# A change to a kernel

A Trainium2 kernel in raw Bass. Each change is traced through the code before it is run; then its result is given, and at the end why.

## The inputs

From the reference program:

~~~python
kernel_name = 'mk_prb_d1_jaxref_r8_cb12b9'
~~~

The reference program's inputs, by name, type and shape:

~~~text
L0_attn_x: float32 [2, 1024, 128]
L0_attn_wq: float32 [128, 1024]
L0_attn_wk_down: float32 [128, 64]
L0_attn_wv_down: float32 [128, 64]
L0_attn_wk_up: float32 [32, 128]
L0_attn_wv_up: float32 [32, 128]
L0_attn_wo: float32 [1024, 128]
L0_ffn_Wqkv: float32 [6, 128, 3072]
L0_ffn_q_scale: float32 [6, 64]
L0_ffn_k_scale: float32 [6, 64]
L0_ffn_Wo: float32 [6, 1024, 128]
L0_ffn_ln_g: float32 [6, 128]
L0_ffn_ln_b: float32 [6, 128]
L0_ffn_W1: float32 [6, 128, 682]
L0_ffn_b1: float32 [6, 682]
L0_ffn_W2: float32 [6, 341, 128]
L0_ffn_b2: float32 [6, 128]
~~~

## The kernel

This version passes the check below. Parts that the changes do not touch are left out, as marked.

~~~python
from contextlib import ExitStack
import numpy as np
import concourse.bass as bass
from concourse import mybir
F32 = mybir.dt.float32
ALU = mybir.AluOpType
ACT = mybir.ActivationFunctionType
AXX = mybir.AxisListType.X
P = 128
B, T, D = 2, 1024, 128
NT = T // P
TILES = B * NT
# ... lines 13 to 15 left out
DEPTH, LH, LD, WIN = 6, 16, 64, 32
HALF = LD // 2
NG = LH // 4
NP = LH // 2
NW = P // WIN
QK_SCALE = 8.0
FF = int(D * 4 * 2 / 3)
FJ = [(0, 128), (128, 128), (256, FF - 256)]
CH = 512
NC = B * T // CH
CR = 8
NEG = -1.0e30
C_ID, C_CEN, C_CAUS, C_ONE, C_CAP, C_MEAN = 0, 128, 256, 384, 416, 416 + 64 * NT
C_N = C_MEAN + 1
(V_QA, V_QB, V_KA, V_KB, V_G, V_B, V_B1A, V_B1G, V_B2) = 0, 1, 2, 3, 4, 5, 6, 9, 12
V_N = 13
def shape_constants():
# ... lines 33 to 37 left out
    c[:, C_CAUS:C_CAUS + P] = np.where(i[None, :] <= i[:, None], 3.0e38, NEG)
# ... lines 39 to 41 left out
    for n in range(NT):
        ok = inside & ((i[:, None] >= WIN) | (k >= WIN)) if n == 0 else inside
        c[:, C_CAP + 64 * n:C_CAP + 64 * (n + 1)] = np.where(ok, 3.0e38, NEG)
# ... lines 45 to 56 left out
def build(nc, x, wq, wkd, wvd, wku, wvuT, wo, wqkv, lwo, w1, w2, par, cst_d, tab_d, out):
    ctx = ExitStack()
    with ctx:
# ... lines 60 to 64 left out
        parv = sb("parv", [P, V_N])
        scales = sb("scales", [P, 4])
        Wqkv = sb("Wqkv", [P, 3 * LH * LD])
        Wo = sb("Wo", [P, NP, D])
        W1 = sb("W1", [P, 2 * FF])
        W2 = sb("W2", [P, 3, D])
        tabs = sb("tabs", [P, 2, 2, 2, T])
        ident = cst[:, C_ID:C_ID + P]
# ... lines 73 to 76 left out
        X = sb("X", [P, B, T + 1])
# ... lines 78 to 80 left out
        kd = [arena[:, 4096 * i:4096 * (i + 1)].rearrange("p (j h t) -> p j h t", j=2 * NG, h=4)
# ... lines 82 to 84 left out
        vs = sb("vs", [P, 2, LH * LD])
        xs = sb("xs", [P, 2, P])
        qr = sb("qr", [P, 2 * NG, P])
        kr = sb("kr", [P, 2 * NG, P])
        sq = sb("sq", [P, 2, CH])
        swp = sb("swp", [P, 2, CH])
        ssc = sb("ssc", [P, 2 * P])
        rs = sb("rs", [P, 4, 2 * LH])
        rke = sb("rke", [P, NG, 4, HALF])
        rq8 = sb("rq8", [P, LH])
        prob = sb("prob", [P, 2, LH * 64])
        nmax = sb("nmax", [P, LH])
        den = sb("den", [P, LH])
        ptile = sb("ptile", [P, NP, P])
        osb = sb("osb", [P, LH, LD])
        otile = sb("otile", [P, NP, P])
        fs = sb("fs", [P, CH])
        xc = sb("xc", [P, CH])
        fsq = sb("fsq", [P, CH])
# ... lines 104 to 115 stand in the diff
        gpt = arena[:, 6144:10240].rearrange("p (h k t) -> p h k t", h=REP, k=NT)
        gwo = arena[:, 10240:11264].rearrange("p (h n) -> p h n", h=GH)
        gkl = arena[0:LAT, 11264:12288]
# ... lines 119 to 127 left out
        gst = ssc
        banks = ctx.enter_context(nc.psum_tensor("banks", [P, 8 * 512], F32))
        def bk(i):
            return banks[:, 512 * i:512 * i + 512]
        def two(i):
            return banks[:, 512 * i:512 * i + 1024]
        scores_ps = two(3).rearrange("p (h k) -> p h k", h=LH)
        outputs_ps = two(5).rearrange("p (h d) -> p h d", h=LH)
        counted = {
            "pe": ("ln_xT wvo_mm lq_mm lk_mm lkk_mm lvl_mm ls_mm lt_mm ly_mm lo_mm v_mm u_mm ss_mm qs_mm ssT_mm "
                   "rkb_mm s_mm pt_mm pv_mm ot_mm wo_mm f_mu f_rb f_var f_a f_g f_out_mm fin_mm").split(),
            "act": ("xs_cp x_init wvo_cp lx_cp lq_cp lkl_cp lvl_cp ls_exp lt_cp ly_cp v_cp u_sq s_exp pt_cp ot_cp ss_cp qs_cp rk_cp f_re f_xc "
                   "f_sq f_gl").split(),
            "dve": ("lo_add st_bn st_ag st_eps ln_x ls_cap ls_max ls_neg ls_rec ls_nrm u_c u_s rs_0 rs_n rs_f ss_cl rqT_cp k_nrm "
                   "s_cap s_max s_sum s_inv o_nrm wo_add zeroed_v f_cp f_eps f_xn f_aff f_h x_new "
# ... lines 143 to 146 left out
        def credit(eng, name):
            for n in counted[name]:
                eng.sem_inc(s[n], CR)
        c_in, w_in, ffw_in, qkvw_in, tab_in = (sem(n) for n in ("c_in", "w_in", "ffw_in", "qkvw_in", "tab_in"))
# ... lines 151 to 173 stand in the diff
        def groups(i):
            return (i + 4) // 4
        def done_groups(j):
# ... lines 177 to 179 left out
        def _(sp):
# ... lines 181 to 205 left out
            sp.wait_ge(s["zeroed_v"], CR + 1)
            with sp.Fori(0, DEPTH) as layer:
                sp.wait_ge(s["x_new"], CR + layer * NC + NC)
# ... lines 209 to 215 stand in the diff
                        sp.wait_ge(s["k_nrm"], CR + G * 2 + 2)
                        for h in range(4):
                            sp.dma_start(kd[par_][32 * h:32 * h + 32, :, h, :], kr[32 * h:32 * h + 32, :, :]).then_inc(kd_in[par_], 16)
                        sp.wait_ge(s["pv_mm"], CR + G - 1)
                        sp.wait_ge(s["v_cp"], CR + G * 2 + 2)
                        for o in range(2):
                            r = 64 * o
                            src = vs[:, par_, 512 * o:512 * (o + 1)]
                            prev = vs[:, 1 - par_, 512 * o:512 * (o + 1)]
                            for w in range(NW):
                                sp.dma_start(vd[par_][r + 32:r + 64, w, o, :], src[32 * w:32 * w + 32, :]).then_inc(vd_in[par_], 16)
                                before = src[32 * w - 32:32 * w, :] if w else prev[96:128, :]
                                sp.dma_start(vd[par_][r:r + 32, w, o, :], before).then_inc(vd_in[par_], 16)
                slots(sp, layer, slot)
# ... lines 230 to 241 left out
        def _(pool):
            credit(pool, "pool")
            pool.memset(X[:, :, 0:1], 0.0).then_inc(s["zeroed"], 1)
# ... lines 245 to 247 left out
            def scale_tables(layer):
                pool.wait_ge(tab_in, layer * 144 + 144)
                for kind in range(2):
                    for fn in range(2):
                        for hf in range(2):
                            v = 2 * kind + hf
                            pool.tensor_tensor(tabs[:, kind, fn, hf, :], tabs[:, kind, fn, hf, :],
                                               scales[:, v:v + 1].to_broadcast([P, T]), ALU.mult).then_inc(s["tab_sc"], 1)
# ... lines 256 to 258 left out
            pool.wait_ge(s["lq_mm"], CR + B * KV * 8)
            pool.memset(ssc[:, :], 0.0).then_inc(s["zeroed"], 1)
# ... lines 261 to 267 stand in the diff
                        pool.wait_ge(s["u_s"], CR + G * 4 + u + 1)
                        dst = kr[:, 4 * u:4 * u + 4, :] if u < 2 else qr[:, 4 * (u - 2):4 * (u - 2) + 4, :]
                        pool.tensor_tensor(dst, dst, swp[:, u % 2, :].rearrange("p (j t) -> p j t", j=4),
                                           ALU.add).then_inc(s["u_rot"], 1)
                    if a:
                        add(0)
                        add(1)
                    if b:
                        sm3 = prob[:, 1 - par_, :].rearrange("p (i h k) -> p i h k", i=2, h=LH // 2)
                        for i in range(2):
                            pool.wait_ge(s["s_max"], CR + G * 2 - 1 + i)
                            m = nmax[:, 8 * i:8 * i + 8].rearrange("p (h o) -> p h o", o=1).to_broadcast([P, LH // 2, 64])
                            pool.tensor_tensor(sm3[:, i, :, :], sm3[:, i, :, :], m, ALU.subtract).then_inc(s["s_sub"], 1)
                        pool.wait_ge(s["rqT_cp"], CR + G)
                        for i in range(2):
                            pool.wait_ge(s["s_sub"], CR + G * 2 - 1 + i)
                            r = rq8[:, 8 * i:8 * i + 8].rearrange("p (h o) -> p h o", o=1).to_broadcast([P, LH // 2, 64])
                            pool.tensor_tensor(sm3[:, i, :, :], sm3[:, i, :, :], r, ALU.mult).then_inc(s["s_rq"], 1)
                    if a:
                        add(2)
                        add(3)
                slots(pool, layer, slot)
                scale_tables(layer + 1)
        @block.scalar
        def _(act):
            credit(act, "act")
            for g4 in range(TILES // 4):
                act.wait_ge(s["ln_xT"], CR + g4 + 1)
                b, t0 = divmod(4 * g4, NT)
                ins = act.activation(X[:, b, 1 + P * t0:1 + P * (t0 + 4)], bk(g4 % 2), ACT.Copy)
# ... lines 298 to 300 left out
            with act.Fori(0, B * KV) as it:
# ... lines 302 to 316 left out
                def exps(j):
# ... lines 318 to 321 left out
                    act.activation(gp[:, j % 2, 0:n], two(2 * (j % 2))[:, 0:n], ACT.Exp, bias=gst[:, 8 + j % 2:9 + j % 2],
# ... lines 323 to 347 left out
            def shift(layer, n, par_):
                act.wait_ge(s["x_new"], CR + layer * NC + n // 4 + 1)
                act.wait_ge(s["u_mm"], CR + (layer * TILES + n) * 4 - 4)
# ... lines 351 to 357 stand in the diff
                        square(G, 0)
                        square(G, 1)
                    if c:
                        for i in range(2):
# ... lines 362 to 367 stand in the diff
                        act.wait_ge(s["rs_n"], CR + (layer * (TILES + 1) + n + 1) * 11)
                        act.activation(rke[:, :, :, :].rearrange("p g h r -> p (g h) r"),
                                       rs[:, 2, LH:2 * LH].rearrange("p (h o) -> p h o", o=1).to_broadcast([P, LH, HALF]),
                                       ACT.Copy).then_inc(s["rk_cp"], 1)
                        act.wait_ge(vd_in[1 - par_], CR + (GK + par_) * 256)
                        for i in range(2):
                            act.wait_ge(s["v_mm"], CR + G * 2 + i + 1)
                            act.activation(vs[:, par_, 512 * i:512 * (i + 1)], bk(i), ACT.Copy).then_inc(s["v_cp"], 1)
                        if more:
                            shift(layer, n + 1, 1 - par_)
                        square(G, 2)
# ... lines 379 to 392 stand in the diff
                        act.wait_ge(s["qs_mm"], CR + G * 2 + u - 1)
                    else:
                        act.wait_ge(s["ss_mm"], CR + G * 2 + u - 1)
                    act.activation(sq[:, u % 2, :], bk(u % 2), ACT.Square).then_inc(s["u_sq"], 1)
                def ln_square(c):
                    F = layer * NC + c
                    act.wait_ge(s["f_mu"], CR + F + 1)
                    act.wait_ge(s["f_xn"], CR + F)
# ... lines 401 to 420 stand in the diff
                        ln_square(c + 2)
        @block.vector
        def _(dve):
            credit(dve, "dve")
            def rsqrt(w, n, name, count):
                x, h, y, q = (w[:, k, 0:n] for k in range(4))
                dve.tensor_scalar(h, x, -0.5, None, ALU.mult).then_inc(s[name], 1)
                dve.tensor_scalar(y.bitcast(mybir.dt.int32), x.bitcast(mybir.dt.int32), -0.5, float(0x5F3759DF),
                                  ALU.mult, ALU.add).then_inc(s[name], 1)
                for k in range(3):
                    dve.wait_ge(s[name], count + 3 * k + 2)
                    dve.tensor_tensor(q, y, y, ALU.mult).then_inc(s[name], 1)
                    dve.wait_ge(s[name], count + 3 * k + 3)
                    dve.tensor_tensor(q, q, h, ALU.mult).then_inc(s[name], 1)
                    dve.wait_ge(s[name], count + 3 * k + 4)
                    dve.scalar_tensor_tensor(y, q, 1.5, y, ALU.add, ALU.mult).then_inc(s[name], 1)
                dve.wait_ge(s[name], count + 11)
# ... lines 438 to 446 left out
            dve.tensor_scalar(rs[:, 0, 0:TILES], ag[:, :, 1], 1e-5, None, ALU.add).then_inc(s["st_eps"], 1)
            dve.wait_ge(s["st_eps"], CR + 1)
            rsqrt(rs, TILES, "rs_0", CR)
            xln = prob[:, :, :].rearrange("p a (t d) -> p (a t) d", d=D)
            for t in range(TILES):
                dve.tensor_scalar(xln[:, t, :], res[:, t, :], ag[:, t, 0:1], rs[:, 2, t:t + 1], ALU.subtract, ALU.mult)\
                   .then_inc(s["ln_x"], 1)
            dve.wait_ge(s["x_init"], CR + TILES // 4)
            dve.sem_inc(s["x_new"], NC)
            def add_out(it, i):
# ... lines 457 to 459 left out
                dve.tensor_tensor(r, bk(7)[:, 0:D], r, ALU.add).then_inc(s["lo_add"], 1)
# ... lines 461 to 492 left out
            with dve.Fori(0, DEPTH) as layer:
                dve.wait_ge(s["tab_sc"], CR + layer * 8 + 8)
                def rotate(G, GK, n, par_, u):
# ... lines 496 to 498 left out
                    if u < 2:
                        dve.wait_ge(kd_in[1 - par_], CR + (GK + par_) * 64)
                        dst = kr[:, 4 * u:4 * u + 4, :]
# ... lines 502 to 508 left out
                    dve.wait_ge(s["u_rot"], CR + G * 4 + u - 1)
                    sw = swp[:, u % 2, :].rearrange("p (g a t) -> p g a t", g=2, a=2)[:, :, ::-1, :]
# ... lines 511 to 517 stand in the diff
                    if a:
                        rotate(G, GK, n, par_, 0)
                        rotate(G, GK, n, par_, 1)
                    if d:
                        dve.wait_ge(s["wo_mm"], CR + G - 2)
                        at = column(n - 3) + 1
                        dve.tensor_tensor(X1f[:, bass.ds(at, P)], bk(7)[:, 0:P], Xf[:, bass.ds(at, P)], ALU.add)\
                           .then_inc(s["wo_add"], 1)
                    if c:
                        dve.wait_ge(s["s_exp"], CR + G - 1)
# ... lines 528 to 540 stand in the diff
                        dve.wait_ge(s["s_rq"], CR + G * 2 - 2)
                        dve.tensor_scalar(rq8[:, :], rs[:, 2, 0:LH], QK_SCALE, None, ALU.mult).then_inc(s["rqT_cp"], 1)
                        cap = cst[:, bass.ds(((n - 1) % NT) * 64 + C_CAP, 64)]
                        dve.wait_ge(s["pt_mm"], CR + G * 2 - 4)
                        for i in range(2):
                            dve.wait_ge(s["s_mm"], CR + G * 2 - 1 + i)
                            dve.tensor_tensor(sm3[:, i, :, :], bk(3 + i).rearrange("p (h k) -> p h k", h=LH // 2),
                                              cap.rearrange("p (o k) -> p o k", o=1).to_broadcast([P, LH // 2, 64]),
# ... lines 549 to 553 left out
                    if a:
                        dve.wait_ge(s["rkb_mm"], CR + G + 1)
                        dve.wait_ge(s["u_rot"], CR + G * 4 + 2)
                        rk = bk(2).rearrange("p (g o t) -> p g o t", g=NG, o=1)
                        for i in range(2):
                            k4 = kr[:, 4 * i:4 * i + 4, :].rearrange("p (g a) t -> p g a t", g=2)
                            dve.tensor_tensor(k4, rk[:, 2 * i:2 * i + 2, :, :].to_broadcast([P, 2, 2, P]), k4, ALU.mult)\
                               .then_inc(s["k_nrm"], 1)
                    if c:
                        dve.wait_ge(s["pv_mm"], CR + G - 1)
                        dve.wait_ge(s["s_inv"], CR + G - 1)
                        dve.tensor_tensor(osb[:, :, :], outputs_ps,
                                          den[:, :].rearrange("p (h o) -> p h o", o=1).to_broadcast([P, LH, LD]),
                                          ALU.mult).then_inc(s["o_nrm"], 1)
# ... lines 568 to 573 stand in the diff
                    dve.wait_ge(s["wo_add"], CR + layer * TILES + (c + 1) * CH // P)
                    dve.wait_ge(s["f_mu"], CR + F)
                    dve.tensor_copy(fs[0:64, :], X1[0:64, b, 1 + t0:1 + t0 + CH]).then_inc(s["f_cp"], 1)
                    dve.tensor_copy(fs[64:128, :], X1[64:128, b, t0:t0 + CH]).then_inc(s["f_cp"], 1)
                def variance(c):
# ... lines 579 to 587 stand in the diff
                    dve.tensor_tensor(xn[:, :], rstd_ps(c), xc[:, :], ALU.mult).then_inc(s["f_xn"], 1)
                    dve.wait_ge(s["f_xn"], CR + F + 1)
                    dve.tensor_scalar(xn[:, :], xn[:, :], parv[:, V_G:V_G + 1], parv[:, V_B:V_B + 1], ALU.mult, ALU.add)\
                       .then_inc(s["f_aff"], 1)
                def gated(c, j):
                    F = layer * NC + c
                    m = FJ[j][1]
                    dve.wait_ge(s["f_a"], CR + F * 3 + j + 1)
                    dve.wait_ge(s["f_gl"], CR + F * 3 + j + 1)
# ... lines 597 to 629 stand in the diff
                dve.tensor_tensor(r4, bk(g4 % 2).rearrange("p (t d) -> p t d", t=4), r4, ALU.add).then_inc(s["fin_add"], 1)
        @block.tensor
        def _(pe):
            credit(pe, "pe")
            def mm(o, l, r, start=True, stop=True):
                return pe.matmul(o, l, r, start=start, stop=stop)
            pe.wait_ge(c_in, 16)
            xln = prob[:, :, :].rearrange("p a (t d) -> p (a t) d", d=D)
            for g4 in range(TILES // 4):
# ... lines 639 to 641 left out
                for k in range(4):
                    ins = pe.transpose(bk(g4 % 2)[:, P * k:P * k + P], xln[:, 4 * g4 + k, :], ident)
                ins.then_inc(s["ln_xT"], 1)
            pe.wait_ge(lat_w, 48)
            for kv in range(KV):
                for h in range(REP):
                    ins = mm(bk(2)[32 * h:32 * h + 32, D * kv:D * kv + D], gwvu, gwo[:, kv * REP + h, :])
                ins.then_inc(s["wvo_mm"], 1)
            with pe.Fori(0, B * KV) as it:
# ... lines 651 to 654 left out
                for i in range(8):
                    if i >= 2:
                        pe.wait_ge(s["lq_cp"], CR + it * 8 + i - 1)
                    mm(bk(i % 2), gwq[:, P * (i // 2):P * (i // 2) + P], gx[:, 512 * (i % 2):512 * (i % 2) + 512])\
                        .then_inc(s["lq_mm"], 1)
                for i in range(2):
                    ins = mm(bk(2 + i)[0:LAT, :], gwk, gx[:, 512 * i:512 * (i + 1)])
# ... lines 662 to 664 left out
                for i in range(2):
                    ins = mm(bk(4 + i), gwku, gkl[:, 512 * i:512 * (i + 1)])
                ins.then_inc(s["lkk_mm"], 1)
                pe.wait_ge(s["ly_cp"], CR + it * NT)
                for t in range(NT):
                    ins = mm(bk(6)[:, LAT * t:LAT * t + LAT], gx[:, P * t:P * t + P], gwv)
# ... lines 671 to 673 left out
                def scores(j):
# ... lines 675 to 678 left out
                    for k in range(0, n, 512):
                        w = min(512, n - k)
                        ins = mm(two(2 * (j % 2))[:, k:k + w], gq[:, h, P * i:P * i + P], gk[:, k:k + w])
                    ins.then_inc(s["ls_mm"], 1)
                def finish(j):
                    i, h = bodies[j]
                    pe.wait_ge(s["ls_nrm"], CR + it * len(bodies) + j + 1)
                    for g in range(groups(i)):
                        k = done_groups(j) + g
                        if k >= 2:
                            pe.wait_ge(s["lt_cp"], CR + it * NTR + k - 1)
                        for q in range(min(4, i + 1 - 4 * g)):
                            kb = 4 * g + q
                            ins = pe.transpose(bk(4 + k % 2)[:, P * q:P * q + P], gp[:, j % 2, P * kb:P * kb + P], ident)
                        ins.then_inc(s["lt_mm"], 1)
                def outputs(i):
# ... lines 695 to 697 left out
                    for kb in range(i + 1):
                        for hh in range(REP):
                            ins = mm(bk(6)[32 * hh:32 * hh + 32, 256:256 + P], gvl[:, kb, :], gpt[:, hh, kb, :],
                                     kb == 0, kb == i)
                    ins.then_inc(s["ly_mm"], 1)
                def project(i):
                    pe.wait_ge(s["ly_cp"], CR + it * NT + i + 1)
                    pe.wait_ge(s["lo_add"], CR + it * NT + i)
                    mm(bk(7)[:, 0:D], gy, gvo[:, bass.ds(it % KV, 1), :].rearrange("p a n -> p (a n)")).then_inc(s["lo_mm"], 1)
                scores(0)
                scores(1)
                for j in range(len(bodies)):
# ... lines 710 to 714 left out
                    finish(j)
# ... lines 716 to 721 left out
            with pe.Fori(0, DEPTH) as layer:
                def unit(G, par_, u):
# ... lines 724 to 727 left out
                    first = (2 * NG if u < 2 else 0) + 4 * (u % 2)
                    for j in range(4):
                        w = Wqkv[:, (first + j) * P:(first + j + 1) * P]
                        ins = mm(bk(u % 2)[:, P * j:P * j + P], w, xs[:, par_, :])
                    ins.then_inc(s["u_mm"], 1)
                def square_sums(G, u, into, name):
                    pe.wait_ge(s["u_sq"], CR + G * 4 + u + 1)
                    for gg in range(2):
                        g = 2 * (u % 2) + gg
                        for a_ in range(2):
                            ins = mm(into[32 * g:32 * g + 32, :], ones4,
                                     sq[:, u % 2, P * (2 * gg + a_):P * (2 * gg + a_ + 1)], a_ == 0, a_ == 1)
                    ins.then_inc(s[name], 1)
                def score_half(q, i):
                    for g in range(2 * i, 2 * i + 2):
                        half = bk(3 + i)[:, 256 * (g % 2):256 * (g % 2) + 256].rearrange("p (h k) -> p h k", h=4)
                        for a_ in range(2):
                            j = 2 * g + a_
                            for w in range(NW):
                                o = half[32 * w:32 * w + 32, :, :]
                                l = qr[:, j, 32 * w:32 * w + 32]
                                if w:
                                    ins = mm(o, l, kd[q][:, j, :, 32 * w - 32:32 * w + 32], a_ == 0, a_ == 1)
                                else:
                                    pe.matmul(o[:, :, 0:32], l, kd[1 - q][:, j, :, 96:128], start=a_ == 0,
                                              stop=a_ == 1, skip_group_check=True)
# ... lines 754 to 760 stand in the diff
                        pe.wait_ge(s["xs_cp"], CR + G * 2 + 2)
                        unit(G, par_, 0)
                        unit(G, par_, 1)
                    if d:
                        pe.wait_ge(s["ot_cp"], CR + (G - 2) * 2)
                        for k in range(NP):
                            ins = mm(bk(7)[:, 0:P], Wo[:, k, :], otile[:, k, :], k == 0, k == NP - 1)
                        ins.then_inc(s["wo_mm"], 1)
                    if c:
                        pe.wait_ge(s["s_exp"], CR + G - 1)
                        pe.wait_ge(s["ot_cp"], CR + G * 2 - 4)
                        for i in range(2):
                            for k in range(4):
# ... lines 774 to 779 stand in the diff
                        square_sums(G, 1, bk(2)[:, P:2 * P], "ss_mm")
                    if b:
                        pe.wait_ge(kd_in[1 - par_], CR + (GK + par_) * 64)
                        pe.wait_ge(s["u_rot"], CR + G * 4)
                        pe.wait_ge(s["s_cap"], CR + G * 2 - 2)
# ... lines 785 to 794 stand in the diff
                        for i in range(2):
                            pe.wait_ge(s["u_s"], CR + G * 4 + 1 + i)
                            mm(bk(i), xs[:, par_, :], Wqkv[:, 2048 + 512 * i:2048 + 512 * (i + 1)]).then_inc(s["v_mm"], 1)
                        pe.wait_ge(s["rk_cp"], CR + G + 1)
                        for g in range(NG):
                            ins = pe.transpose(bk(2)[:, P * g:P * g + P], rke[:, g, :, :].rearrange("p h r -> p (h r)"), ident)
                        ins.then_inc(s["rkb_mm"], 1)
                    if c:
                        pe.wait_ge(vd_in[par_], CR + GK * 256)
                        for i in range(2):
                            pe.wait_ge(s["pt_cp"], CR + (G - 2) * 2 + i + 1)
                            for k in range(4):
                                for w in range(NW):
                                    pr = 4 * i + k
                                    rhs = vd[par_][:, w, :, 64 * pr:64 * pr + 64]
                                    ins = mm(bk(5 + i)[32 * w:32 * w + 32, P * k:P * k + P].rearrange("p (o d) -> p o d", o=2),
                                             ptile[:, pr, 32 * w:32 * w + 32], rhs)
                        ins.then_inc(s["pv_mm"], 1)
                    if a:
                        unit(G, par_, 2)
# ... lines 815 to 820 stand in the diff
                    for i in range(2):
                        if a and i:
                            square_sums(G, 3, bk(7)[:, 0:P], "qs_mm")
                            pe.wait_ge(s["qs_cp"], CR + G + 1)
                        if c:
                            for k in range(4):
                                pr = 4 * i + k
# ... lines 828 to 833 stand in the diff
                    pe.wait_ge(s["f_cp"], CR + F * 2 + 2)
                    if c == 0:
                        pe.wait_ge(s["u_s"], CR + (layer + 1) * TILES * 4)
                    else:
                        pe.wait_ge(s["f_sq"], CR + F)
                    mm(centred_ps(c), centre, fs[:, :]).then_inc(s["f_mu"], 1)
                def var(c):
                    F = layer * NC + c
                    pe.wait_ge(s["f_sq"], CR + F + 1)
                    pe.wait_ge(s["f_xn"], CR + F)
                    for k in range(4):
                        ins = mm(rstd_ps(c)[:, k:k + 1], fsq[:, P * k:P * k + P], meanw)
                    ins.then_inc(s["f_var"], 1)
                def rstd_rows(c):
                    F = layer * NC + c
                    pe.wait_ge(s["f_re"], CR + F + 1)
                    for k in range(4):
                        ins = pe.transpose(rstd_ps(c)[:, P * k:P * k + P], fre[:, k, :], ident)
                    ins.then_inc(s["f_rb"], 1)
                def up(c, j):
                    F = layer * NC + c
                    j0, m = FJ[j]
                    pe.wait_ge(s["f_aff"], CR + F + 1)
# ... lines 857 to 894 stand in the diff
                    pe.wait_ge(s["fin_add"], CR + g4 - 1)
                b, t0 = divmod(4 * g4, NT)
                for k in range(4):
                    ins = pe.transpose(bk(g4 % 2)[:, P * k:P * k + P], X[:, b, 1 + P * (t0 + k):1 + P * (t0 + k + 1)], ident)
                ins.then_inc(s["fin_mm"], 1)
_OUT = ("out_0_dram", (B, T, D))
def kernel(L0_attn_x, L0_attn_wq, L0_attn_wk_down, L0_attn_wv_down, L0_attn_wk_up, L0_attn_wv_up, L0_attn_wo,
# ... lines 902 to 906 left out
    w = a(L0_ffn_Wqkv).reshape(DEPTH, D, 3, NG, 4, 2, HALF)
    qk = w[:, :, 0:2].transpose(0, 1, 2, 3, 5, 4, 6).reshape(DEPTH, D, -1)
    v = a(L0_ffn_Wqkv)[:, :, 2 * LH * LD:].reshape(DEPTH, D, NP, 2, LD).transpose(0, 1, 3, 2, 4).reshape(DEPTH, D, -1)
# ... lines 910 to 915 left out
    par[:, :, V_G], par[:, :, V_B], par[:, :, V_B2] = a(L0_ffn_ln_g), a(L0_ffn_ln_b), a(L0_ffn_b2)
    for j, (j0, m) in enumerate(FJ):
        par[:, 0:m, V_B1A + j] = a(L0_ffn_b1)[:, j0:j0 + m]
        par[:, 0:m, V_B1G + j] = a(L0_ffn_b1)[:, FF + j0:FF + j0 + m]
    cst, tabs = shape_constants()
    ins = {
        "x": a(L0_attn_x),
        "wq": a(L0_attn_wq).reshape(D, KV, REP * GD).transpose(1, 0, 2),
        "wkd": a(L0_attn_wk_down).reshape(D, KV, LAT).transpose(1, 0, 2),
        "wvd": a(L0_attn_wv_down).reshape(D, KV, LAT).transpose(1, 0, 2),
        "wku": a(L0_attn_wk_up),
# ... lines 927 to 946 left out
~~~

## The check

Each version is built for the chip and then run in the instruction-level simulator with its race detector on. The run must end, and the outputs must be finite and agree with the reference within bounds. A version can fail by a data race, a semaphore race, a deadlock, NaN or inf, wrong values, a read of memory that it has not written, or a refusal by the build. The simulator fills memory that was never written with NaN and refuses most reads of bytes that still belong to an earlier tile.

## Change 1, to the kernel above

~~~diff
--- before.py
+++ after.py
@@ -104,12 +104,8 @@
         fr = sb("fr", [P, 4, NT])
         fre = sb("fre", [P, 4, P])
         xn = sb("xn", [P, CH])
-        gl = [ptile[:, 0:4, :].rearrange("p a b -> p (a b)"),
-              ptile[:, 4:8, :].rearrange("p a b -> p (a b)"),
-              osb[:, 0:8, :].rearrange("p a b -> p (a b)")]
-        hb = [otile[:, 0:4, :].rearrange("p a b -> p (a b)"),
-              otile[:, 4:8, :].rearrange("p a b -> p (a b)"),
-              osb[:, 8:16, :].rearrange("p a b -> p (a b)")]
+        gl = [sq[:, 0, :], sq[:, 1, :], kr[:, 0:4, :].rearrange("p a b -> p (a b)")]
+        hb = [swp[:, 0, :], swp[:, 1, :], kr[:, 4:8, :].rearrange("p a b -> p (a b)")]
         gq = arena[:, 0:4096].rearrange("p (h t) -> p h t", h=REP)
         gk = arena[:, 4096:5120]
         gx = arena[:, 5120:6144]
@@ -151,23 +147,26 @@
         xl_in, lat_w, lat_wq, out_in = (sem(n) for n in ("xl_in", "lat_w", "lat_wq", "out_in"))
         kd_in, vd_in = [sem("kd_in0"), sem("kd_in1")], [sem("vd_in0"), sem("vd_in1")]
         block = ctx.enter_context(nc.Block())
-        def slots(eng, layer, slot, after=lambda n: None):
+        def slots(eng, layer, slot, after=lambda n, where: None):
+            def steps(n):
+                return lambda where: after(n, where)
             def flags(n):
-                return n < TILES, 1 <= n <= TILES, 2 <= n <= TILES + 1, n >= 3, n + 1 < TILES
+                return n < TILES, 1 <= n <= TILES, 2 <= n <= TILES + 1, n >= 3, n + 1 < TILES, steps(n)
             for n in range(4):
                 slot(layer, n // 2, n % 2, *flags(n))
             with eng.Fori(2, TILES // 2 - 1) as k:
-                slot(layer, k, 0, True, True, True, True, True)
-                slot(layer, k, 1, True, True, True, True, True)
+                slot(layer, k, 0, True, True, True, True, True, lambda where: None)
+                slot(layer, k, 1, True, True, True, True, True, lambda where: None)
             for n in range(TILES - 2, TILES + 3):
                 slot(layer, n // 2, n % 2, *flags(n))
-                after(n)
         def column(n):
             return n * P + n // NT
         def centred_ps(c):
-            return bk(2) if c else bk(0)
+            return bk((0, 4, 2, 2)[c])
         def rstd_ps(c):
-            return bk(7) if c else bk(1)
+            return bk((1, 1, 7, 7)[c])
+        def out_ps(c):
+            return bk((2, 5, 6, 5)[c])
         Xf = X[:, :, :].rearrange("p b t -> p (b t)")
         X1f = X1[:, :, :].rearrange("p b t -> p (b t)")
         bodies = [(i, h) for i in range(NT) for h in range(REP)]
@@ -209,7 +208,7 @@
                 sp.dma_start(parv[:, :], par[bass.ds(layer, 1), :, :].rearrange("a p n -> p (a n)")).then_inc(w_in, 16)
                 sp.dma_start(W1[:, :], w1[bass.ds(layer, 1), :, :].rearrange("a p n -> p (a n)")).then_inc(ffw_in, 16)
                 sp.dma_start(W2[:, :, :], w2[bass.ds(layer, 1), :, :, :].rearrange("a p k n -> p (a k) n")).then_inc(ffw_in, 16)
-                def slot(layer, k, par_, a, b, c, d, more):
+                def slot(layer, k, par_, a, b, c, d, more, step):
                     n = k * 2 + par_
                     G, GK = layer * TILES + n, layer * (TILES // 2) + k
                     if a:
@@ -261,7 +260,7 @@
             for i in range(2):
                 pool.memset(arena[:, 4096 * i:4096 * (i + 1)], 0.0).then_inc(s["zeroed"], 1)
             with pool.Fori(0, DEPTH) as layer:
-                def slot(layer, k, par_, a, b, c, d, more):
+                def slot(layer, k, par_, a, b, c, d, more, step):
                     n = k * 2 + par_
                     G, GK = layer * TILES + n, layer * (TILES // 2) + k
                     def add(u):
@@ -351,7 +350,7 @@
                 act.activation(xs[0:64, par_, :], Xf[0:64, bass.ds(column(n) + 1, P)], ACT.Copy).then_inc(s["xs_cp"], 1)
                 act.activation(xs[64:128, par_, :], Xf[64:128, bass.ds(column(n), P)], ACT.Copy).then_inc(s["xs_cp"], 1)
             with act.Fori(0, DEPTH) as layer:
-                def slot(layer, k, par_, a, b, c, d, more):
+                def slot(layer, k, par_, a, b, c, d, more, step):
                     n = k * 2 + par_
                     G, GK = layer * TILES + n, layer * (TILES // 2) + k
                     if a:
@@ -362,6 +361,7 @@
                             act.wait_ge(s["pt_mm"], CR + (G - 2) * 2 + i + 1)
                             act.activation(ptile[:, 4 * i:4 * i + 4, :], bk(5 + i).rearrange("p (k t) -> p k t", k=4),
                                            ACT.Copy).then_inc(s["pt_cp"], 1)
+                    step("mid")
                     if a:
                         act.wait_ge(s["ss_mm"], CR + G * 2 + 2)
                         act.activation(ssc[:, P:2 * P], bk(2)[:, P:2 * P], ACT.Copy).then_inc(s["ss_cp"], 1)
@@ -379,14 +379,20 @@
                         square(G, 3)
                         act.wait_ge(s["qs_mm"], CR + G * 2 + 2)
                         act.activation(ssc[:, 0:P], bk(7)[:, 0:P], ACT.Copy).then_inc(s["qs_cp"], 1)
-                    if b:
+                    def exponentials():
                         act.wait_ge(s["s_rq"], CR + G * 2)
                         act.activation(prob[:, 1 - par_, :], prob[:, 1 - par_, :], ACT.Exp).then_inc(s["s_exp"], 1)
+                    if b and a:
+                        exponentials()
+                    step("late")
                     if c:
                         for i in range(2):
                             act.wait_ge(s["ot_mm"], CR + (G - 2) * 2 + i + 1)
                             act.activation(otile[:, 4 * i:4 * i + 4, :], bk(5 + 2 * i).rearrange("p (k t) -> p k t", k=4),
                                            ACT.Copy).then_inc(s["ot_cp"], 1)
+                    if b and not a:
+                        exponentials()
+                    step("end")
                 def square(G, u):
                     act.wait_ge(s["u_mm"], CR + G * 4 + u + 1)
                     if u < 2:
@@ -401,20 +407,38 @@
                     act.activation(xc[:, :], centred_ps(c), ACT.Copy).then_inc(s["f_xc"], 1)
                     act.activation(fsq[:, :], centred_ps(c), ACT.Square).then_inc(s["f_sq"], 1)
                 def spread_rstd(c):
-                    act.wait_ge(s["rs_f"], CR + (layer * NC + c + 1) * 11)
-                    act.activation(fre[:, :, :], fr[:, 2, 0:4].rearrange("p (t o) -> p t o", o=1).to_broadcast([P, 4, P]),
+                    if c:
+                        act.wait_ge(s["rs_f"], CR + (layer * (NC - 1) + c) * 11)
+                        rstd = fr[:, 2, 0:4]
+                    else:
+                        act.wait_ge(s["rs_n"], CR + (layer + 1) * (TILES + 1) * 11)
+                        rstd = rs[:, 2, LH:LH + 4]
+                    act.activation(fre[:, :, :], rstd.rearrange("p (t o) -> p t o", o=1).to_broadcast([P, 4, P]),
                                    ACT.Copy).then_inc(s["f_re"], 1)
+                def gelu(c, j):
+                    F, m = layer * NC + c, FJ[j][1]
+                    act.wait_ge(s["f_g"], CR + F * 3 + j + 1)
+                    act.wait_ge(s["f_h"], CR + F * 3 + j - 2)
+                    act.activation(gl[j][0:m, :], bk(3 + j % 2)[0:m, :], ACT.Gelu,
+                                   bias=parv[0:m, V_B1G + j:V_B1G + j + 1]).then_inc(s["f_gl"], 1)
+                def early(n, where):
+                    if (n, where) == (TILES - 1, "end"):
+                        ln_square(0)
+                    if (n, where) == (TILES, "mid"):
+                        spread_rstd(0)
+                    if (n, where) == (TILES, "end"):
+                        gelu(0, 0)
+                    if (n, where) == (TILES + 1, "mid"):
+                        gelu(0, 1)
+                    if (n, where) == (TILES + 1, "late"):
+                        gelu(0, 2)
+                        ln_square(1)
                 shift(layer, 0, 0)
-                slots(act, layer, slot, lambda n: {TILES - 1: lambda: ln_square(0), TILES: lambda: spread_rstd(0)}
-                      .get(n, lambda: None)())
-                ln_square(1)
+                slots(act, layer, slot, early)
                 for c in range(NC):
-                    F = layer * NC + c
-                    for j, (_, m) in enumerate(FJ):
-                        act.wait_ge(s["f_g"], CR + F * 3 + j + 1)
-                        act.wait_ge(s["f_h"], CR + F * 3 + j - 2)
-                        act.activation(gl[j][0:m, :], bk(3 + j % 2)[0:m, :], ACT.Gelu,
-                                       bias=parv[0:m, V_B1G + j:V_B1G + j + 1]).then_inc(s["f_gl"], 1)
+                    if c:
+                        for j in range(3):
+                            gelu(c, j)
                     if c + 1 < NC:
                         spread_rstd(c + 1)
                     if c + 2 < NC:
@@ -511,7 +535,7 @@
                     for g in range(2):
                         ins = dve.tensor_tensor(sw[:, g, :, :], src[:, g, :, :], tb[:, 1, :, :], ALU.mult)
                     ins.then_inc(s["u_s"], 1)
-                def slot(layer, k, par_, a, b, c, d, more):
+                def slot(layer, k, par_, a, b, c, d, more, step):
                     n = k * 2 + par_
                     G, GK = layer * TILES + n, layer * (TILES // 2) + k
                     sm3 = prob[:, 1 - par_, :].rearrange("p (i h k) -> p i h k", i=2, h=LH // 2)
@@ -528,13 +552,16 @@
                         dve.reduce_sum(den[:, :], prob[:, par_, :].rearrange("p (h k) -> p h k", h=LH), AXX).then_inc(s["s_sum"], 1)
                         dve.wait_ge(s["s_sum"], CR + G - 1)
                         dve.reciprocal(den[:, :], den[:, :]).then_inc(s["s_inv"], 1)
+                    step("mid")
                     if a or b:
                         N = layer * (TILES + 1) + n
                         dve.wait_ge(s["ssT_mm"], CR + N + 1)
                         dve.wait_ge(s["rk_cp"], CR + G)
-                        dve.tensor_scalar(rs[:, 0, :].rearrange("p (g h) -> p g h", g=2 * NG),
-                                          bk(2)[:, 0:2 * P].rearrange("p (g h) -> p g h", g=2 * NG)[:, :, 0:4], 1e-24, None,
+                        gs = 2 * NG if a else NG
+                        dve.tensor_scalar(rs[:, 0, 0:4 * gs].rearrange("p (g h) -> p g h", g=gs),
+                                          bk(2)[:, 0:32 * gs].rearrange("p (g h) -> p g h", g=gs)[:, :, 0:4], 1e-24, None,
                                           ALU.max).then_inc(s["ss_cl"], 1)
+                        step("norms")
                         dve.wait_ge(s["ss_cl"], CR + N + 1)
                         rsqrt(rs, 2 * LH, "rs_n", CR + N * 11)
                     if b:
@@ -568,6 +595,7 @@
                     if a:
                         rotate(G, GK, n, par_, 2)
                         rotate(G, GK, n, par_, 3)
+                    step("end")
                 def shifted(c):
                     F = layer * NC + c
                     b, t0 = divmod(c * CH, T)
@@ -579,9 +607,11 @@
                     F = layer * NC + c
                     dve.wait_ge(s["f_var"], CR + F + 1)
                     dve.wait_ge(s["f_re"], CR + F)
-                    dve.tensor_scalar(fr[:, 0, 0:4], rstd_ps(c)[:, 0:4], 1e-5, None, ALU.add).then_inc(s["f_eps"], 1)
+                    to = fr[:, 0, 0:4] if c else rs[:, 0, LH:LH + 4]
+                    dve.tensor_scalar(to, rstd_ps(c)[:, 0:4], 1e-5, None, ALU.add).then_inc(s["f_eps"], 1)
                     dve.wait_ge(s["f_eps"], CR + F + 1)
-                    rsqrt(fr, 4, "rs_f", CR + F * 11)
+                    if c:
+                        rsqrt(fr, 4, "rs_f", CR + (layer * (NC - 1) + c - 1) * 11)
                 def affine(c):
                     F = layer * NC + c
                     dve.wait_ge(s["f_rb"], CR + F + 1)
@@ -597,33 +627,42 @@
                     dve.wait_ge(s["f_out_mm"], CR + F)
                     dve.scalar_tensor_tensor(hb[j][0:m, :], bk(j % 2)[0:m, :], parv[0:m, V_B1A + j:V_B1A + j + 1],
                                              gl[j][0:m, :], ALU.add, ALU.mult).then_inc(s["f_h"], 1)
-                def between(n):
-                    if n == TILES - 2:
-                        shifted(0)
-                    if n == TILES:
-                        variance(0)
-                    if n == TILES + 1:
-                        dve.wait_ge(w_in, layer * 16 + 16)
-                        affine(0)
-                        shifted(1)
-                slots(dve, layer, slot, between)
-                for c in range(NC):
+                def finish(c):
                     F = layer * NC + c
-                    more = c + 1 < NC
-                    gated(c, 0)
-                    if more:
-                        variance(c + 1)
-                    gated(c, 1)
-                    gated(c, 2)
-                    if c + 2 < NC:
-                        shifted(c + 2)
-                    if more:
-                        affine(c + 1)
                     b, t0 = divmod(c * CH, T)
                     dve.wait_ge(s["f_out_mm"], CR + F + 1)
                     dve.wait_ge(s["xs_cp"], CR + (layer + 1) * TILES * 2)
-                    dve.scalar_tensor_tensor(X[:, b, 1 + t0:1 + t0 + CH], bk(5 + c % 2), parv[:, V_B2:V_B2 + 1],
+                    dve.scalar_tensor_tensor(X[:, b, 1 + t0:1 + t0 + CH], out_ps(c), parv[:, V_B2:V_B2 + 1],
                                              X1[:, b, 1 + t0:1 + t0 + CH], ALU.add, ALU.add).then_inc(s["x_new"], 1)
+                def early(n, where):
+                    if (n, where) == (TILES - 2, "end"):
+                        shifted(0)
+                    if (n, where) == (TILES, "mid"):
+                        shifted(1)
+                    if (n, where) == (TILES, "norms"):
+                        variance(0)
+                    if (n, where) == (TILES, "end"):
+                        dve.wait_ge(w_in, layer * 16 + 16)
+                        affine(0)
+                    if (n, where) == (TILES + 1, "mid"):
+                        gated(0, 0)
+                        gated(0, 1)
+                    if (n, where) == (TILES + 1, "end"):
+                        gated(0, 2)
+                        variance(1)
+                slots(dve, layer, slot, early)
+                for c in range(NC):
+                    if c:
+                        gated(c, 0)
+                        if c + 1 < NC:
+                            variance(c + 1)
+                        gated(c, 1)
+                        gated(c, 2)
+                    if c + 2 < NC:
+                        shifted(c + 2)
+                    if c + 1 < NC:
+                        affine(c + 1)
+                    finish(c)
             for g4 in range(TILES // 4):
                 dve.wait_ge(s["fin_mm"], CR + g4 + 1)
                 r4 = res[:, 4 * g4:4 * g4 + 4, :]
@@ -754,7 +793,7 @@
                                     ins = pe.matmul(o[:, :, 32:64], l, kd[q][:, j, :, 0:32], start=False,
                                                     stop=a_ == 1, skip_group_check=True)
                     ins.then_inc(s["s_mm"], 1)
-                def slot(layer, k, par_, a, b, c, d, more):
+                def slot(layer, k, par_, a, b, c, d, more, step):
                     n = k * 2 + par_
                     G, GK = layer * TILES + n, layer * (TILES // 2) + k
                     if a:
@@ -774,6 +813,7 @@
                                 ins = pe.transpose(bk(5 + i)[:, P * k:P * k + P],
                                                    prob[:, par_, P * (4 * i + k):P * (4 * i + k + 1)], ident)
                             ins.then_inc(s["pt_mm"], 1)
+                    step("mid")
                     if a:
                         pe.wait_ge(s["k_nrm"], CR + G * 2)
                         square_sums(G, 0, bk(2)[:, P:2 * P], "ss_mm")
@@ -785,10 +825,11 @@
                         score_half(1 - par_, 0)
                     if a or b:
                         pe.wait_ge(s["qs_cp"], CR + G)
+                        ins = pe.transpose(bk(2)[:, 0:P], ssc[:, 0:P], ident)
                         if a:
                             pe.wait_ge(s["ss_cp"], CR + G + 1)
-                        pe.transpose(bk(2)[:, 0:P], ssc[:, 0:P], ident)
-                        pe.transpose(bk(2)[:, P:2 * P], ssc[:, P:2 * P], ident).then_inc(s["ssT_mm"], 1)
+                            ins = pe.transpose(bk(2)[:, P:2 * P], ssc[:, P:2 * P], ident)
+                        ins.then_inc(s["ssT_mm"], 1)
                     if b:
                         score_half(1 - par_, 1)
                     if a:
@@ -815,6 +856,7 @@
                         unit(G, par_, 3)
                         pe.wait_ge(s["wo_add"], CR + G - 2)
                         square_sums(G, 2, bk(7)[:, 0:P], "qs_mm")
+                    step("late")
                     if c:
                         pe.wait_ge(s["o_nrm"], CR + G - 1)
                         pe.wait_ge(s["wo_add"], CR + G - 2)
@@ -828,6 +870,7 @@
                                 ins = pe.transpose(bk(5 + 2 * i)[:, P * k:P * k + P],
                                                    osb[:, 2 * pr:2 * pr + 2, :].rearrange("p a d -> p (a d)"), ident)
                             ins.then_inc(s["ot_mm"], 1)
+                    step("end")
                 pe.wait_ge(qkvw_in, layer * 32 + 32)
                 def mean(c):
                     F = layer * NC + c
@@ -857,38 +900,56 @@
                     pe.wait_ge(s["f_h"], CR + F * 3 + (j - 1 if j == 2 else 0))
                     mm(bk(3 + j % 2)[0:m, :], W1[:, FF + j0:FF + j0 + m], xn[:, :]).then_inc(s["f_g"], 1)
                     mm(bk(j % 2)[0:m, :], W1[:, j0:j0 + m], xn[:, :]).then_inc(s["f_a"], 1)
-                def between(n):
-                    if n == TILES - 1:
+                def down(c, steps):
+                    F = layer * NC + c
+                    if c >= 2:
+                        pe.wait_ge(s["x_new"], CR + NC + F - 1)
+                    for j in steps:
+                        j0, m = FJ[j]
+                        pe.wait_ge(s["f_h"], CR + F * 3 + j + 1)
+                        ins = mm(out_ps(c), W2[0:m, j, :], hb[j][0:m, :], j == 0, j == 2)
+                        if j == 2:
+                            ins.then_inc(s["f_out_mm"], 1)
+                def early(n, where):
+                    if (n, where) == (TILES - 1, "end"):
                         mean(0)
-                    if n == TILES:
+                    if (n, where) == (TILES, "mid"):
                         var(0)
-                    if n == TILES + 1:
+                    if (n, where) == (TILES, "late"):
                         rstd_rows(0)
-                slots(pe, layer, slot, between)
-                mean(1)
-                pe.wait_ge(ffw_in, layer * 32 + 32)
+                    if (n, where) == (TILES, "end"):
+                        pe.wait_ge(ffw_in, layer * 32 + 32)
+                        up(0, 0)
+                    if (n, where) == (TILES + 1, "mid"):
+                        up(0, 1)
+                    if (n, where) == (TILES + 1, "late"):
+                        up(0, 2)
+                        pe.wait_ge(s["f_gl"], CR + layer * NC * 3 + 2)
+                        mean(1)
+                    if (n, where) == (TILES + 1, "end"):
+                        down(0, range(3))
+                        var(1)
+                slots(pe, layer, slot, early)
                 for c in range(NC):
-                    F = layer * NC + c
-                    more = c + 1 < NC
-                    up(c, 0)
-                    if more:
+                    if c:
+                        up(c, 0)
+                        if c + 1 < NC:
+                            var(c + 1)
+                        up(c, 1)
+                        up(c, 2)
+                        if c == 1:
+                            pe.wait_ge(s["ot_cp"], CR + (layer + 1) * TILES * 2)
+                        down(c, range(2))
+                    if c + 1 < NC:
+                        rstd_rows(c + 1)
+                    if c:
+                        down(c, range(2, 3))
+                    if c + 2 < NC:
+                        if c == 0:
+                            pe.wait_ge(s["x_new"], CR + NC + layer * NC + 1)
+                        mean(c + 2)
                         if c == 0:
                             pe.wait_ge(s["wo_add"], CR + (layer + 1) * TILES)
-                        var(c + 1)
-                    up(c, 1)
-                    up(c, 2)
-                    if c == 0:
-                        pe.wait_ge(s["ot_cp"], CR + (layer + 1) * TILES * 2)
-                    if c >= 2:
-                        pe.wait_ge(s["x_new"], CR + NC + F - 1)
-                    for j, (j0, m) in enumerate(FJ):
-                        if j == 2 and more:
-                            rstd_rows(c + 1)
-                        pe.wait_ge(s["f_h"], CR + F * 3 + j + 1)
-                        ins = mm(bk(5 + c % 2), W2[0:m, j, :], hb[j][0:m, :], j == 0, j == 2)
-                    ins.then_inc(s["f_out_mm"], 1)
-                    if c + 2 < NC:
-                        mean(c + 2)
             pe.wait_ge(s["x_new"], CR + NC + DEPTH * NC)
             for g4 in range(TILES // 4):
                 if g4 >= 2:
~~~

### Trace

1. Hunks, in order.
 - `gl`/`hb` move from ptile/otile/osb to `sq`, `swp`, `kr`.
 - `slots` gains a `step` callback; `centred_ps` becomes banks 0,4,2,2, `rstd_ps` 1,1,7,7, and the new `out_ps` 2,5,6,5.
 - SP and Pool slots only take the extra argument.
 - ACT: chunk 0's FFN work is placed at "mid"/"late"/"end" of slots 15 to 17; at slot 16 the exponentials come after `ot_cp`; `spread_rstd(0)` reads `rs`.
 - DVE: the clamp reads half the columns when `a` is false; `variance(0)` writes `rs[:, 0, LH:LH+4]`; `finish` is split off.
 - PE: the q transpose into bank 2 moves above the `ss_cp` wait; `down` is split off; chunk 0 goes into the tail slots.

2. Flags. TILES=16. Slot 15 has a,b,c,d true. Slot 16 has b,c,d. Slot 17 has c,d. Slot 18 has d. All five engines use the same new signature. The middle slots get a lambda that does nothing.

3. Is `kr` free when `gelu(0, 2)` writes `gl[2]`? The readers are tile 15's DMAs into kd. At slot 16 PE waits `kd_in[1 - par_]` for all eight odd tiles. Scores, `s_cap`, `s_max`, `s_sub`, `s_rq` and `s_exp` follow, and ACT reaches slot 17 only after that exponential. The kd wait closes it.

4. Is `swp` free for `hb[0]` at slot 17? Pool's last adds are units 2 and 3 of tile 15. PE waits `u_rot` at CR+G*4 with G=16, which is all 64 of layer 0, before the scores that DVE waits for. `sq` was last read by PE for `qs_mm`, which ACT awaited at slot 15. In the next layer, `u_mm` comes from PE after `down(3)`, so `sq` and `swp` are not overwritten early. Gelu waits f_h at 3F+j-2, which is exactly `gated(c-1, j)`.

5. Counts for the folded rsqrt. `rs_n` grows 11 per slot over 17 slots, and `spread_rstd(0)` waits (layer+1)*17*11, the end of slot 16. `rs_f` now runs for chunks 1 to 3: bases layer*33+0, 11, 22, with waits at 11, 22, 33. Columns 20 to 31 of `rs[:, 0]` keep tile 15's clamped norms, so they are written and positive. Only q columns 0:16 and variance columns 16:20 are used. These counts agree.

6. Deadlock across the tail. ACT slot 16 "mid" waits for DVE's `rs_n`, which needs `f_var` (PE 16 "mid", fed by ACT 15 "end") and `ssT_mm`. Neither needs later ACT work. PE "late" waits `f_re`; DVE "end" waits `f_rb`; PE "end" waits `f_aff`; ACT "end" waits `f_g`. Slot 17: PE `up(0,2)` waits f_h 1, from DVE "mid"; `gated(0,1)` waits `gelu(0,1)` at ACT "mid"; `gelu(0,2)` follows PE "late". The chain advances without a cycle.

7. Banks in the FFN.
 - `up(0,0)` writes banks 3 and 0 after `f_aff`, hence after DVE's slot 16 `s_cap`.
 - `mean(1)` writes bank 4 after `f_gl` reaches 2, so `gelu(0,1)` has read it.
 - `down(0)` writes bank 2, each step after its own f_h; the norms were read at slot 16.
 - `mean(2)` in bank 2 waits x_new for `finish(0)`.
 - `var(2)` in bank 7 comes after the wait on all 16 `wo_add`.
 - `down(1)` in bank 5 waits all `ot_cp`; `down(3)` waits x_new for `finish(1)`.
 - Splitting `down` around `rstd_rows` interleaves no second group in banks 5 or 6.

8. The moved transpose. Formerly, with `a` true, PE waited `ss_cp` at CR+G+1 and only then wrote bank 2. Now the order is `pe.wait_ge(s["qs_cp"], CR + G)`, then `ins = pe.transpose(bk(2)[:, 0:P], ssc[:, 0:P], ident)`, and only then `pe.wait_ge(s["ss_cp"], CR + G + 1)`. Meanwhile ACT waits `ss_mm` at CR+G*2+2 and runs `act.activation(ssc[:, P:2 * P], bk(2)[:, P:2 * P], ACT.Copy)`. The bytes differ, columns 0:128 against 128:256. Both are in bank 2 on all four quadrants.

9. Does another wait order the two? By hand, layer 0, slot 0: G=0, `b` is false. PE runs `square_sums(0)` and `square_sums(1)` into bank 2 and raises `ss_mm` to CR+2. `qs_cp` at CR+0 is met already, since the credit gives CR. PE goes straight to the transpose while ACT, released by the same `ss_mm`, reads bank 2. Nothing separates them.

10. A middle slot, G=5: the `kd_in`, `u_rot` and `s_cap` waits all concern tile 4, and `qs_cp` at CR+5 is also tile 4's copy, earlier than this slot's `ss_cp` on ACT. `score_half(0)` delays PE but orders nothing against ACT. Slot 15 is alike. At slot 16 `a` is false and no `ss_cp` runs, so the move is harmless only there.

11. Does disjointness of columns help? The Trainium skill's PSUM page says a TensorE write and a ScalarE read on one bank and quadrant at once raise `PSUM_COLLISION`, disjoint columns included, and that PSUM must be guarded by bank and quadrant, not by address. The removed ordering was that guard. The `ssc` operand itself is sound, since the q half was written by the earlier `qs_cp` or by Pool's memset.

12. Weighing. Reuse of `sq`, `swp` and `kr`, the semaphore totals and the tail order close. The one fault is the unordered pair on bank 2, PE transpose against ACT's `ss_cp` copy, first possible in slot 0 of layer 0, where PE goes straight from `ss_mm` to the transpose. Values would probably survive where no bank rule is applied, which leaves some chance of a pass. Lines left out in `unit` and `rotate` come after or concern banks 0 and 1 by their visible parts. The forecast is a PSUM bank conflict reported as a data race.

Verdict before the run: it fails with a data race (chance of passing: 27 in 100).

### Result

The version failed with a data race.

~~~text
PsumBankConflict: PSUM bank conflict (core 0): Activation READ(banks) and the earlier PE WRITE(banks) both use PSUM bank 2, partitions 0-31, and nothing orders them: the earlier instruction is PE instruction #1497 and engine Activation is only synchronized with PE instructions through #1496.
Prior Instruction I-5230 :  PE Matmult wait:S[qs_cp]>=R[PE_tmp_5227] out=[dt.float32@banks_set+1024:[[4096, 128], [1, 128]]] in=[dt.float32@cst_set:[[929, 128], [1, 128]], dt.float32@ssc_set:[[256, 128], [1, 128]]] start_tensor_calc=True stop_tensor_calc=True is_transpose=True tile_size=(128, 128) tile_position=(0, 0) 
Current Instruction I-1322 : ACT Activation wait:S[ss_mm]>=R[Activation_tmp_1319] out=[dt.float32@ssc_set+128:[[256, 128], [1, 128]]] in=[dt.float32@banks_set+1152:[[4096, 128], [1, 128]], 0, 1, 0] func=ActivationFunctionType.Copy  update:S[ss_cp]++1
~~~

## Why change 1 failed

Another version passed the same check. Against the failing version:

~~~diff
--- before.py
+++ after.py
@@ -825,9 +825,10 @@
                         score_half(1 - par_, 0)
                     if a or b:
                         pe.wait_ge(s["qs_cp"], CR + G)
+                        if a:
+                            pe.wait_ge(s["ss_cp"], CR + G + 1)
                         ins = pe.transpose(bk(2)[:, 0:P], ssc[:, 0:P], ident)
                         if a:
-                            pe.wait_ge(s["ss_cp"], CR + G + 1)
                             ins = pe.transpose(bk(2)[:, P:2 * P], ssc[:, P:2 * P], ident)
                         ins.then_inc(s["ssT_mm"], 1)
                     if b:
~~~

In a slot with `a` true, PE ends `square_sums(G, 1, bk(2)[:, P:2 * P], "ss_mm")`. That count releases ACT's `act.activation(ssc[:, P:2 * P], bk(2)[:, P:2 * P], ACT.Copy)`, which reads bank 2.

Change 1 put `ins = pe.transpose(bk(2)[:, 0:P], ssc[:, 0:P], ident)` before `pe.wait_ge(s["ss_cp"], CR + G + 1)`. The only wait directly ahead of it, `qs_cp` at `CR + G`, counts the previous tile's copy. So PE may write columns 0:128 of bank 2 while ACT reads columns 128:256. The message names this pair: PE #1497 waiting on `qs_cp`, and ACT I-1322, ordered with PE only through #1496, likely the last `ss_mm` matmul.

The deciding rule is in the message and in the Trainium skill's PSUM page: two engines on one bank and quadrant must be ordered, even at disjoint columns. In the passing kernel the `ss_cp` wait stood before both transposes.

The repair's added pair, `if a:` with that wait, restores the order, so it is a cure. Without it a chip would be exposed too: that page reports `PSUM_COLLISION` and mostly wrong read data when the accesses overlap. The chip case is not run.

The trace in hindsight. The forecast was right, by the real cause. Steps 8 and 9 decided it: the transpose moved above the `ss_cp` wait, and no other wait separates it from ACT's copy.

Step 10 is false in "the `kd_in`, `u_rot` and `s_cap` waits all concern tile 4". At G=5 the `s_cap` wait is `CR + G * 2 - 2` = CR+8; at two caps per tile that covers tiles 0 to 3. Its conclusion stands, since none of these waits orders PE after ACT's copy.

Step 12 sets aside left-out lines of `unit` and `rotate` by inference from their visible parts.

The passing version settles, for the simulator, the doubts about reused buffers, counts and the tail order in steps 3 to 7, which it keeps unchanged.

To carry over. When a TensorE write moves above a wait, check which other engine's access to the same PSUM bank and quadrant that wait ordered. Disjoint columns and an operand that is already valid do not make the move safe.
